# A change to a kernel

A Trainium2 kernel in raw Bass. Each change is traced through the code before it is run; then its result is given, and at the end why.

## The inputs

The reference program's inputs, by name, type and shape:

~~~text
x: float32 [4, 256, 256]
ctx_1024: float32 [4, 256, 128]
L0_attn_wq: float32 [256, 256]
L0_attn_wk: float32 [256, 64]
L0_attn_wv: float32 [256, 64]
L0_attn_wo: float32 [256, 256]
L0_xattn_Wq: float32 [128, 128]
L0_xattn_bq: float32 [128]
L0_xattn_Wk: float32 [128, 128]
L0_xattn_bk: float32 [128]
L0_ffn_Wr: float32 [8, 256]
L0_ffn_Wg: float32 [8, 176, 256]
L0_ffn_Wu: float32 [8, 176, 256]
L0_ffn_Wd: float32 [8, 256, 176]
L0_ffn_Wsg: float32 [352, 256]
L0_ffn_Wsu: float32 [352, 256]
L0_ffn_Wsd: float32 [256, 352]
~~~

## The kernel

This version passes the check below. Parts that the changes do not touch are left out, as marked.

~~~python
from contextlib import ExitStack
import numpy as np
import concourse.bass as bass
from concourse import mybir
F32 = mybir.dt.float32
F32R = mybir.dt.float32r
BF16 = mybir.dt.bfloat16
ACT = mybir.ActivationFunctionType
ALU = mybir.AluOpType
AX_X = mybir.AxisListType.X
P = 128
B, T, D = 4, 256, 256
TC = T // P
DC = D // P
NH, NKV, HD = 32, 8, 8
REP = NH // NKV
CTX = 128
E, FE, FS = 8, 176, 352
F = E * FE + FS
NCH = -(-F // P)
FN = [min(P, F - c * P) for c in range(NCH)]
HALF = 512
NHALF = B * T // HALF
WRING = 6
WOWN = 3
EPS = 1e-5
MASKED = -3e38
SCALE = float(HD) ** -0.5
COMBOS = [(0, 0), (0, 1), (1, 0), (1, 1), (0, 2), (2, 0)]
MROW = len(COMBOS) * HD
GUW = 2 * DC * P
WW = GUW + D
NW = E + 1
RING = 6
SU = 24
EARLY = WRING
STEP = [(c, h) for h in range(NHALF) for c in range(EARLY)] + [(c, h) for c in range(EARLY, NCH) for h in range(NHALF)]
STEPS = len(STEP)
def program_order():
    placed = []
    def put(base, *stages):
        placed.extend((base + pos, len(placed) + k, name, b, u) for k, (pos, name, b, u) in enumerate(stages))
    def finish(base, c):
        put(base, (0.5, "times_v", c, 3), (1.5, "times_v", c, 4), (2.5, "times_v", c, 5), (3.5, "TIMES_V", c, 1),
            (3.7, "turn", c, 0), (4.7, "TURN", c, 0), (5.7, "turn", c, 1), (6.7, "TURN", c, 1),
            (8.2, "flip_y", c, 0), (9.2, "FLIP_Y", c, 0), (10.2, "wo", c, 0), (11.2, "NORM1", c, 0), (12.6, "NORM1", c, 1))
    def finish2(base, c):
        put(base, (15.7, "flip_x1", c, 0), (16.7, "FLIP_X1", c, 0), (17.7, "xm", c, 0), (18.7, "NORM2", c, 0),
            (20.1, "NORM2", c, 1), (24.5, "flip_x2", c, 0), (25.3, "FLIP_X2", c, 0),
            (27.0, "logits", c, 0), (27.5, "LOGITS", c, 0))
    put(-100, (0, "proj", 0, 0), (1, "PROJ", 0, 0), (2, "turn_v", 0, 0), (3, "TURN_V", 0, 0))
    put(-50, *[(u, "mx", 0, u) for u in range(SU)], (4, "proj", 1, 0), (5, "PROJ", 1, 0))
    put(-25, (0, "route", 0, 0), (0.1, "ROUTE", 0, 0))
    for b in range(B):
        base = 100 * b
        put(base, *[(u, "at", b, u) for u in range(SU)], (14.4, "times_v", b, 0), (15.4, "times_v", b, 1),
            (16.4, "times_v", b, 2), (18.2, "TIMES_V", b, 0))
        if b + 1 < B:
            m0, mr = (0.3, 0.9) if b == 0 else (9.3, 0.5)
            put(base, *[(m0 + mr * u, "mx", b + 1, u) for u in range(SU)], (21, "turn_v", b + 1, 0), (21.8, "TURN_V", b + 1, 0),
                (m0 + mr * 23 + 1.3, "route", b + 1, 0), (m0 + mr * 23 + 1.7, "ROUTE", b + 1, 0))
        if b + 2 < B:
            put(base, (23.3, "proj", b + 2, 0), (23.6, "PROJ", b + 2, 0))
        put(base, (12.2, "xa_qk", b, 0), (13.2, "XA_QK", b, 0), (14, "xa_energy", b, 0), (14.8, "XA_ENERGY", b, 0), (16.2, "XA_SCALE", b, 0),
            (19.5, "xa_flip", b, 0), (20.5, "XA_FLIP", b, 0))
        if b >= 1:
            finish(base, b - 1)
            if b < B - 1:
                finish2(base, b - 1)
        if b >= 2:
            put(base, (3.0, "turn_gate", b - 2, 0), (3.4, "TURN_GATE", b - 2, 0))
        if b < WOWN:
            put(base, (24.9, "WEIGHTS", b, 0))
    base = 100 * B
    c, d = B - 2, B - 1
    put(base, (-1.3, "flip_x1", c, 0), (-1.2, "FLIP_X1", c, 0),
        (-1.1, "times_v", d, 3), (-1.1, "times_v", d, 4), (-1.1, "times_v", d, 5), (-0.6, "TIMES_V", d, 1),
        (-0.5, "open", 0, 0), (0.2, "WEIGHTS", 3, 0), (3.2, "WEIGHTS", 4, 0), (6.2, "WEIGHTS", 5, 0),
        (0.5, "turn", d, 0), (1.0, "TURN", d, 0), (1.5, "turn", d, 1), (1.9, "TURN", d, 1),
        (2.5, "xm", c, 0), (3.0, "NORM2", c, 0), (3.5, "flip_y", d, 0), (4.0, "FLIP_Y", d, 0), (4.3, "NORM2", c, 1),
        (5.1, "wo", d, 0), (5.5, "NORM1", d, 0), (6.0, "flip_x2", c, 0), (6.4, "FLIP_X2", c, 0), (6.8, "NORM1", d, 1),
        (7.1, "logits", c, 0), (7.5, "LOGITS", c, 0), (8.5, "flip_x1", d, 0), (9.1, "FLIP_X1", d, 0),
        (10.1, "xm", d, 0), (10.5, "NORM2", d, 0), (11.8, "NORM2", d, 1), (12.1, "turn_gate", c, 0), (12.5, "TURN_GATE", c, 0),
        (13.8, "flip_x2", d, 0), (14.5, "FLIP_X2", d, 0), (15.5, "logits", d, 0), (16.1, "LOGITS", d, 0),
        (20.1, "turn_gate", d, 0), (20.4, "TURN_GATE", d, 0), (3 * EARLY + 6.6, "open", 1, 0))
    for n in range(STEPS):
        put(base, (3 * n, "gate_up", n, 0), (3 * n + 1, "gate_up", n, 1), (3 * n + 1.6, "SILU", n, 0), (3 * n + 1.8, "PROD", n, 0),
            (3 * n + 5, "spread", n, 0), (3 * n + 5.3, "HID", n, 0), (3 * n + 5.4, "HID_HI", n, 0), (3 * n + 5.5, "HID_LO", n, 0),
            (3 * n + 8.1, "down", n, 0))
    for c in range(WRING, NCH):
        put(base, (3 * STEP.index((c - WRING, NHALF - 1)) + 9.5, "WEIGHTS", c, 0))
    put(base, (3 * (STEPS - 1) + 5.9, "LAST_NORM", 0, 0), (3 * (STEPS - 1) + 8.6, "LAST_NORM", 1, 0))
    return [x[2:] for x in sorted(placed)]
def build_layer(nc, x_tok, x_T, ctx_T, w_qkv, w_o, xa_w, xa_b, w_r, w_ffn,
                c_ident, c_identb, c_mask, c_sel, c_lower, out):
    with ExitStack() as ctx:
        def sb(name, shape, dt=F32):
            return ctx.enter_context(nc.sbuf_tensor(name, shape, dt))
        def sem(name):
            return ctx.enter_context(nc.semaphore(name))
# ... lines 101 to 119 left out
        KT = [sb(f"KT{i}", [P, NKV, T], BF16) for i in range(2)]
        V = [sb(f"V{i}", [P, TC, NKV, 32]) for i in range(2)]
        negmax = sb("negmax", [P, TC, NH])
        rest_m = sb("rest_m", [P, TC, NH])
        ones = sb("ones", [3, NKV * T], BF16)
        part_m = sb("part_m", [P, TC, 3, NH], BF16)
        mrow = sb("mrow", [3 * NH, T], BF16)
        oT = sb("oT", [P, 2, TC, 512])
        rden = sb("rden", [P, REP * 4])
        y = sb("y", [P, TC, D])
        yT = sb("yT", [P, DC, T])
# ... lines 131 to 141 left out
        xae = sb("xae", [P, TC, T])
        xal = sb("xal", [P, TC])
        xar = sb("xar", [P, TC])
        attT = [sb(f"attT{i}", [P, TC, T]) for i in range(2)]
        x2 = sb("x2", [P, B * TC, D])
        x2T_hi = sb("x2T_hi", [P, DC, B * T], F32R)
        x2T_lo = sb("x2T_lo", [P, DC, B * T], F32R)
        lmax = sb("lmax", [P, TC])
        lexp = sb("lexp", [P, TC, E])
        lsum = sb("lsum", [P, TC])
        score = sb("score", [P, TC, E])
        above = sb("above", [P, TC, E, E])
        equal = sb("equal", [P, TC, E, E])
        lsub = sb("lsub", [P, TC, E])
        rank = sb("rank", [P, TC, E])
        gatew = sb("gatew", [P, TC, NW])
        rest_g = sb("rest_g", [P, TC, NW])
        part_g = sb("part_g", [P, TC, 3, NW], BF16)
        gateT = sb("gateT", [3 * NW, B * T], BF16)
        w_in = sb("w_in", [P, 2, WW])
        w_hi = [sb(f"w_hi{i}", [P, WW], F32R) for i in range(WOWN)]
        w_lo = [sb(f"w_lo{i}", [P, WW], F32R) for i in range(WOWN)]
        zero = sb("zero", [P, 512], BF16)
        with ExitStack() as attention:
            probs = attention.enter_context(nc.sbuf_tensor("probs", [P, RING, 3, 512], F32))
            QT = [attention.enter_context(nc.sbuf_tensor(f"QT{i}", [P, NH, T], BF16)) for i in range(2)]
# ... lines 168 to 175 left out
        bank = [ctx.enter_context(nc.psum_tensor(f"bank{i}", [P, 512], F32)) for i in range(8)]
        ST = bank[0:2]
        SQ = bank[2:4]
        PV = bank[4:6]
        M0, M1 = bank[6:8]
        GU = [(bank[4], bank[5]) if n % 2 == 0 else (bank[2], bank[3]) if n < EARLY else (M0, M1) for n in range(STEPS)]
# ... lines 182 to 187 left out
        ld_w = [sem(f"ld_w{i}") for i in range(2)]
        init_v = sem("init_v")
        init_p = sem("init_p")
        init_qt = sem("init_qt")
# ... lines 192 to 196 left out
        v_done = sem("v_done")
        mid_done = sem("mid_done")
        parts_done = sem("parts_done")
        qk_rows = [sem(f"qk_rows{i}") for i in range(2)]
        sq_done = sem("sq_done")
        max_done = sem("max_done")
        mparts_done = sem("mparts_done")
        mT_done = sem("mT_done")
        mrow_done = sem("mrow_done")
        m_rows = sem("m_rows")
        st_done = sem("st_done")
        exp_done = sem("exp_done")
        causal_done = sem("causal_done")
        pv_done = sem("pv_done")
        oT_done = sem("oT_done")
        ot_done = sem("ot_done")
        y_done = sem("y_done")
        yt_done = sem("yt_done")
        yT_done = sem("yT_done")
# ... lines 216 to 236 left out
        lg_done = sem("lg_done")
        lsub_done = sem("lsub_done")
        lexp_done = sem("lexp_done")
        gparts_done = sem("gparts_done")
        gT_done = sem("gT_done")
# ... lines 242 to 255 left out
        order = program_order()
        def write(stages):
            for name, b, u in order:
                if name in stages:
                    stages[name](b, u)
        ROWS = 16 * 2 * len(COMBOS)
        block = ctx.enter_context(nc.Block())
        @block.sync
        def _(sp):
            def load(dst, src, s):
                sp.dma_start(dst, src).then_inc(s, 16)
            def load_xT(b):
                load(xT_s[:, b % 2], x_T[:, :, b * T:(b + 1) * T], ld_xT[b])
            def load_ctxT(b):
                load(ctxT_s[:, b % 2], ctx_T[:, b * T:(b + 1) * T], ld_ctxT[b])
            load(wqkv_s[:], w_qkv, ld["wqkv"])
            load_xT(0)
            load(identb[:], c_identb, ld["identb"])
            load(mask[:], c_mask, ld["mask"])
            load(ident[:], c_ident, ld["ident"])
            load_xT(1)
            load(xaw_s[:], xa_w, ld["xaw"])
            load_ctxT(0)
            load(xab_s[:], xa_b, ld["xab"])
            load_ctxT(1)
            load(wr_s[:], w_r, ld["wr"])
            def rows(b):
                i = b % 2
                if b < 2:
                    sp.wait_ge(init_qt, 1)
                    sp.wait_ge(init_p, b + 2 + (b > 0))
                    sp.dma_start(KT[i][MROW:MROW + 3, :, :], ones[:]).then_inc(ones_rows, 16)
                else:
                    sp.wait_ge(st_done, SU * (b - 1))
                for part, ready in enumerate((hi_done, mid_done, parts_done)):
                    sp.wait_ge(ready, 2 * (b + 1))
                    for c, (pq, pk) in enumerate(COMBOS):
                        r = slice(HD * c, HD * (c + 1))
                        if pk == part:
                            sp.dma_start(KT[i][r, :, :], part_k[64:, pk, :]).then_inc(qk_rows[i], 16)
                        if pq == part:
                            sp.dma_start(QT[i][r, :, :], part_q[:, pq, :]).then_inc(qk_rows[i], 16)
                if b == 0:
                    for c in range(2):
                        load(w_in[:, c], w_ffn[c], ld_w[c])
                    load(x_s[:], x_tok, ld["x"])
                    load(wo_s[:], w_o, ld["wo"])
                    load(lower[:], c_lower, ld["lower"])
                    load(sel[:], c_sel, ld["sel"])
            def max_rows(b):
                sp.wait_ge(mrow_done, b + 1)
                sp.dma_start(QT[b % 2][MROW:MROW + 3, :, :], mrow[:]).then_inc(m_rows, 16)
                if b + 2 < B:
                    load_xT(b + 2)
                if 1 <= b < B - 1:
                    sp.wait_ge(xqk_done, b)
                    load_ctxT(b + 1)
            def weights(c):
                if c + 2 < NCH:
                    sp.wait_ge(whi_done, c + 1)
                    sp.wait_ge(wlo_done, c + 1)
                    load(w_in[:, c % 2], w_ffn[c + 2], ld_w[c % 2])
            def store(h):
                sp.wait_ge(out_done, h + 1)
                sp.dma_start(out[h], x_s[:, 2 * TC * h:2 * TC * (h + 1), :]).then_inc(stored, 16)
            write({"PROJ": lambda b, u: rows(b), "ROUTE": lambda b, u: max_rows(b),
                   "WEIGHTS": lambda c, u: weights(c), "LAST_NORM": lambda h, u: store(h)})
            sp.wait_ge(stored, 16 * NHALF)
        @block.tensor
        def _(pe):
            readers = {"M0": [], "M1": []}
            def take(name, *read_by):
                for s, value in readers[name]:
                    pe.wait_ge(s, value)
                readers[name] = list(read_by)
            def proj(b, u):
                if b == 0:
                    pe.wait_ge(ld["wqkv"], 16)
                pe.wait_ge(ld_xT[b], 16)
                take("M0", (parts_done, 2 * b + 1))
                take("M1", (vT_done, b + 1), (parts_done, 2 * (b + 1)))
                xT = xT_s[:, b % 2]
                for dst, w0 in ((M0[:, 0:T], 0), (M0[:, T:2 * T], P), (M1[:, 0:T], 2 * P)):
                    for c in range(DC):
                        last = pe.matmul(dst, wqkv_s[:, c, w0:w0 + P], xT[:, c, :], start=(c == 0), stop=(c == DC - 1))
                last.then_inc(proj_done, 1)
            def turn_v(b, u):
                pe.wait_ge(vT_done, b + 1)
                if b == 0:
                    pe.wait_ge(ld["ident"], 16)
                take("M1", (v_done, b + 1))
                for t in range(TC):
                    last = pe.transpose(M1[:, t * 64:(t + 1) * 64], vT[:, t * P:(t + 1) * P], ident[0:64, 0:64])
                last.then_inc(vt_done, 1)
            def mx(b, u):
                i = b % 2
                n = SU * b + u
                if u == 0:
                    pe.wait_ge(qk_rows[i], ROWS * (b // 2 + 1))
                    if b == 0:
                        pe.wait_ge(ld["mask"], 16)
                        pe.wait_ge(ld["identb"], 16)
                if n >= 2:
                    pe.wait_ge(max_done, n - 1)
                o = SQ[n % 2]
                if u < 8:
                    pe.matmul(o[:, :], identb[:], mask[:, :, :], start=True, stop=False, skip_group_check=True)
                    for h in range(4):
                        last = pe.matmul(o[:, h * P:(h + 1) * P], QT[i][0:MROW, 4 * u + h, 0:P], KT[i][0:MROW, u, 0:P],
                                         start=False, stop=True, skip_group_check=True)
                else:
                    h0 = 2 * (u - 8)
                    ov = o[:, :].rearrange("p (h k) -> p h k", h=2)
                    pe.matmul(ov[:, :, P:T], identb[:], mask[:, 0:2, :], start=True, stop=False,
                              skip_group_check=True)
                    for h in range(2):
                        last = pe.matmul(ov[:, h, :], QT[i][0:MROW, h0 + h, P:T], KT[i][0:MROW, h0 // REP, :],
                                         start=False, stop=True, skip_group_check=True)
                last.then_inc(sq_done, 1)
            def route(b, u):
                pe.wait_ge(mparts_done, b + 1)
                take("M0", (mrow_done, b + 1))
                for q in range(TC):
                    last = pe.transpose(M0b[0:3 * NH, q * P:(q + 1) * P],
                                        part_m[:, q, :, :].rearrange("p a h -> p (a h)"), identb[:])
                last.then_inc(mT_done, 1)
            TILES = ((0, 0), (0, 1), (1, 1))
            def at(b, u):
                i = b % 2
                g, (kc, q) = u // 3, TILES[u % 3]
                n = SU * b + u
                if u == 0:
                    pe.wait_ge(m_rows, 16 * (b + 1))
                    if b == 0:
                        pe.wait_ge(ones_rows, 32)
                if n >= 2:
                    pe.wait_ge(exp_done, n - 1)
                pe.matmul(ST[n % 2][:, :], KT[i][:, g, kc * P:(kc + 1) * P],
                          QT[i][:, REP * g:REP * (g + 1), q * P:(q + 1) * P], start=True, stop=True).then_inc(st_done, 1)
            def times_v(b, u):
                quad, k3 = divmod(u, 3)
# ... lines 397 to 411 left out
            def turn(b, quad):
                pe.wait_ge(oT_done, 2 * b + quad + 1)
                for q in range(TC):
                    take(("M0", "M1")[q], (y_done, 4 * b + 2 * quad + q + 1))
                    for h in range(REP):
                        last = pe.transpose((M0, M1)[q][:, h * P:(h + 1) * P], oT[:, quad, q, h * P:(h + 1) * P], ident[:])
                    last.then_inc(ot_done, 1)
            def flip(src):
                for c in range(DC):
                    for q in range(TC):
                        last = pe.transpose(M0[:, c * T + q * P:c * T + (q + 1) * P], src[:, q, c * P:(c + 1) * P], ident[:])
                return last
            def times(lhsT, rhs):
                for q in range(TC):
                    for c in range(DC):
                        last = pe.matmul(M1[:, q * D:(q + 1) * D], lhsT[:, c, q * P:(q + 1) * P], rhs[:, c, :],
                                         start=(c == 0), stop=(c == DC - 1))
                return last
            def flip_y(b, u):
                pe.wait_ge(y_done, 4 * (b + 1))
                take("M0", (yT_done, b + 1))
                flip(y).then_inc(yt_done, 1)
            def wo(b, u):
                pe.wait_ge(yT_done, b + 1)
                if b == 0:
                    pe.wait_ge(ld["wo"], 16)
                take("M1", (res1_done, b + 1))
                times(yT, wo_s).then_inc(wo_done, 1)
            def flip_x1(b, u):
                pe.wait_ge(x1_done, b + 1)
                take("M0", (x1T_done, b + 1))
                flip(x1).then_inc(x1t_done, 1)
            def xm(b, u):
                pe.wait_ge(x1T_done, b + 1)
                pe.wait_ge(attT_done, b + 1)
                take("M1", (res2_done, b + 1))
                times(x1T, attT[b % 2]).then_inc(xm_done, 1)
            def flip_x2(b, u):
                pe.wait_ge(x2_done, b + 1)
                take("M0", (x2hi_done, b + 1), (x2lo_done, b + 1))
                flip(x2[:, b * TC:(b + 1) * TC, :]).then_inc(x2t_done, 1)
            def logits(b, u):
                pe.wait_ge(x2hi_done, b + 1)
                pe.wait_ge(x2lo_done, b + 1)
                if b == 0:
                    pe.wait_ge(wr_done, 2)
                take("M1", (lsub_done, b + 1))
                for q in range(TC):
                    tok = slice(b * T + q * P, b * T + (q + 1) * P)
                    n = 0
                    for xs, ws in ((x2T_hi, wr_hi), (x2T_hi, wr_lo), (x2T_lo, wr_hi)):
                        for c in range(DC):
                            last = pe.matmul(M1[:, q * E:(q + 1) * E], xs[:, c, tok], ws[:, c, :],
                                             start=(n == 0), stop=(n == 5))
                            n += 1
                last.then_inc(lg_done, 1)
            def turn_gate(b, u):
                pe.wait_ge(gparts_done, b + 1)
                take("M0", (gateT_done, b + 1))
                for q in range(TC):
                    last = pe.transpose(M0b[0:3 * NW, q * P:(q + 1) * P],
                                        part_g[:, q, :, :].rearrange("p a e -> p (a e)"), identb[:])
                last.then_inc(gT_done, 1)
            def xa_qk(b, u):
                pe.wait_ge(ld_ctxT[b], 16)
                if b == 0:
                    pe.wait_ge(ld["xaw"], 16)
                take("M0", (xqk_sb, 2 * (b + 1)))
                for j in range(2):
                    last = pe.matmul(M0[:, j * T:(j + 1) * T], xaw_s[:, j, :], ctxT_s[:, b % 2, :], start=True, stop=True)
                last.then_inc(xqk_done, 1)
            def xa_energy(b, u):
                pe.wait_ge(xqk_sb, 2 * (b + 1))
                take("M1", (xexp_done, 2 * (b + 1)))
                for r in range(TC):
                    last = pe.matmul(M1[:, r * T:(r + 1) * T], xaqk[:, 0, r * P:(r + 1) * P], xaqk[:, 1, :],
                                     start=True, stop=True)
                last.then_inc(xen_done, 1)
            def xa_flip(b, u):
                pe.wait_ge(xatt_done, 2 * (b + 1))
                take("M0", (attT_done, b + 1))
                flip(xae).then_inc(xat_done, 1)
            def open_sums(h, u):
                if h == 0:
                    pe.wait_ge(exp_done, SU * B)
                else:
                    pe.wait_ge(hid_done, EARLY)
                for k in range(2 * h, 2 * h + 2):
                    pe.matmul(bank[k][:, :], zero[:, 0:P], zero[:, :], start=True, stop=False, skip_group_check=True)
            def gate_up(n, j):
# ... lines 502 to 504 left out
                if j == 0:
# ... lines 506 to 510 left out
                    if n == 1:
                        pe.wait_ge(max_done, SU * B)
                    if n == EARLY:
                        pe.wait_ge(x2hi_done, B)
# ... lines 515 to 528 left out
            def spread(n, u):
                c, half = STEP[n]
                fn = FN[c]
                if n == 0:
                    pe.wait_ge(ld["sel"], 16)
                    pe.wait_ge(gateT_done, B // 2)
                if n == EARLY:
                    pe.wait_ge(gateT_done, B)
                pe.wait_ge(silu_done, n + 1)
                pe.matmul(GU[n][0][0:fn, :], sel[:, c * P:c * P + fn],
                          gateT[:, half * HALF:(half + 1) * HALF], start=True, stop=True).then_inc(spread_done, 1)
            def down(n, u):
                c, half = STEP[n]
                fn = FN[c]
                pe.wait_ge(hhi_done, n + 1)
                pe.wait_ge(hlo_done, n + 1)
                for t4 in range(HALF // P):
                    t = half * (HALF // P) + t4
                    for hs, ws in ((h_hi, w_hi), (h_hi, w_lo), (h_lo, w_hi)):
                        last = pe.matmul(bank[t // 2][:, (t % 2) * D:(t % 2 + 1) * D], hs[n % 2][0:fn, t4 * P:(t4 + 1) * P],
                                         ws[c % WRING][0:fn, GUW:WW],
                                         start=False, stop=False, skip_group_check=True)
                last.then_inc(down_done, 1)
# ... lines 552 to 556 left out
        def _(act):
            def copy(dst, src):
                return nc.scalar.activation(dst, src, ACT.Copy)
            def proj(b, u):
                act.wait_ge(proj_done, b + 1)
                if b >= 1:
                    act.wait_ge(qk_rows[(b - 1) % 2], ROWS * ((b - 1) // 2 + 1))
                copy(part_q[:, 0, :], M0[:, :]).then_inc(hi_done, 1)
                copy(part_k[64:, 0, :], M1[64:, 0:T]).then_inc(hi_done, 1)
                if b >= 1:
                    act.wait_ge(vt_done, b)
                copy(vT[:], M1[0:64, 0:T]).then_inc(vT_done, 1)
            def turn_v(b, u):
                act.wait_ge(vt_done, b + 1)
                if b == 0:
                    act.wait_ge(init_v, 4)
                if b >= 2:
                    act.wait_ge(pv_done, 2 * (b - 1))
                copy(V[b % 2][:, :, :, 0:HD],
                     M1[:, 0:TC * 64].rearrange("p (t g d) -> p t g d", t=TC, g=NKV)).then_inc(v_done, 1)
            def route(b, u):
                act.wait_ge(mT_done, b + 1)
                if b >= 1:
                    act.wait_ge(m_rows, 16 * b)
                copy(mrow[:], M0b[0:3 * NH, 0:T]).then_inc(mrow_done, 1)
            def at(b, u):
                g, k = u // 3, u % 3
                n = SU * b + u
                slot = 8 * b + g
                if k == 0 and slot >= RING:
                    act.wait_ge(pv_done, (slot - RING) // 4 + 1)
                act.wait_ge(st_done, n + 1)
                nc.scalar.activation(probs[:, slot % RING, k, :], ST[n % 2][:, :], ACT.Exp,
                                     scale=SCALE).then_inc(exp_done, 1)
            def take_out(b, quad):
                act.wait_ge(pv_done, 2 * b + quad + 1)
                if b >= 1:
                    act.wait_ge(ot_done, 4 * b - 2 + 2 * quad)
                copy(oT[:, quad, 0, :], PV[0][:, :])
                copy(oT[:, quad, 1, :], PV[1][:, :]).then_inc(oT_done, 1)
            def flip_y(b, u):
                act.wait_ge(yt_done, b + 1)
                if b >= 1:
                    act.wait_ge(wo_done, b)
                copy(yT[:, :, :].rearrange("p c t -> p (c t)"), M0[:, :]).then_inc(yT_done, 1)
            def flip_x1(b, u):
                act.wait_ge(x1t_done, b + 1)
                if b >= 1:
                    act.wait_ge(xm_done, b)
                copy(x1T[:, :, :].rearrange("p c t -> p (c t)"), M0[:, :]).then_inc(x1T_done, 1)
            def flip_x2(b, u):
                act.wait_ge(x2t_done, b + 1)
                copy(x2T_hi[:, :, b * T:(b + 1) * T], M0[:, :].rearrange("p (c t) -> p c t", c=DC)).then_inc(x2hi_done, 1)
            def logits(b, u):
                act.wait_ge(lsub_done, b + 1)
                nc.scalar.activation(lexp[:], lsub[:], ACT.Exp).then_inc(lexp_done, 1)
            def turn_gate(b, u):
                act.wait_ge(gT_done, b + 1)
                copy(gateT[:, b * T:(b + 1) * T], M0b[0:3 * NW, 0:T]).then_inc(gateT_done, 1)
            def xa_energy(b, u):
                act.wait_ge(xmax_done, b + 1)
                if b >= 1:
                    act.wait_ge(xat_done, b)
                for r in range(TC):
                    nc.scalar.activation(xae[:, r, :], M1[:, r * T:(r + 1) * T], ACT.Exp, bias=xam[:, r:r + 1],
                                         accum_out=xal[:, r:r + 1]).then_inc(xexp_done, 1)
            def xa_flip(b, u):
                act.wait_ge(xat_done, b + 1)
                if b >= 2:
                    act.wait_ge(xm_done, b - 1)
                copy(attT[b % 2][:, :, :].rearrange("p c t -> p (c t)"), M0[:, :]).then_inc(attT_done, 1)
            def silu(n, u):
                fn = FN[STEP[n][0]]
                act.wait_ge(gu_done, 2 * n + 1)
                if n == 0:
                    act.wait_ge(pv_done, 2 * B)
                if n >= 2:
                    act.wait_ge(prod_done, n - 1)
                nc.scalar.activation(sg[n % 2][0:fn, :], GU[n][0][0:fn, :], ACT.Silu).then_inc(silu_done, 1)
            def hidden_hi(n, u):
                fn = FN[STEP[n][0]]
                act.wait_ge(hid_done, n + 1)
                if n >= 2:
                    act.wait_ge(down_done, n - 1)
                copy(h_hi[n % 2][0:fn, :], hid[n % 2][0:fn, :]).then_inc(hhi_done, 1)
            write({"PROJ": proj, "TURN_V": turn_v, "ROUTE": route, "at": at, "TIMES_V": take_out, "FLIP_Y": flip_y,
                   "FLIP_X1": flip_x1, "FLIP_X2": flip_x2, "LOGITS": logits, "TURN_GATE": turn_gate,
                   "XA_ENERGY": xa_energy, "XA_FLIP": xa_flip, "SILU": silu, "HID_HI": hidden_hi})
        @block.vector
        def _(v):
            ve = nc.vector
            own = [0]
            def step(ins):
                own[0] += 1
                return ins.then_inc(dve, 1)
            def settle():
                v.wait_ge(dve, own[0])
            ve.memset(QT[0][:, :, :].rearrange("p a b -> p (a b)").bitcast(F32), 0.0).then_inc(init_qt, 1)
            ve.memset(zero[:], 0.0).then_inc(init_v, 1)
            ve.memset(mhalf[:], -0.5).then_inc(init_v, 1)
            for i in range(2):
                step(ve.memset(V[i][:], 0.0))
            settle()
            for i in range(2):
                ve.memset(V[i][:, :, :, HD:HD + 1], 1.0).then_inc(init_v, 1)
            ve.memset(gatew[:, :, E:NW], 1.0).then_inc(init_v, 1)
            def proj(b, u):
                v.wait_ge(hi_done, 2 * (b + 1))
                if b >= 1:
                    v.wait_ge(parts_done, 2 * b)
                step(ve.tensor_tensor(rest_q, M0[:, :], part_q[:, 0, :], ALU.subtract))
                v.wait_ge(vT_done, b + 1)
                step(ve.tensor_tensor(rest_k[64:, :], M1[64:, 0:T], part_k[64:, 0, :], ALU.subtract))
                settle()
                ve.tensor_copy(part_q[:, 1, :], rest_q).then_inc(mid_done, 1)
                ve.tensor_copy(part_k[64:, 1, :], rest_k[64:, :]).then_inc(mid_done, 1)
                v.wait_ge(mid_done, 2 * (b + 1))
                ve.tensor_tensor(part_q[:, 2, :], rest_q, part_q[:, 1, :], ALU.subtract).then_inc(parts_done, 1)
                ve.tensor_tensor(part_k[64:, 2, :], rest_k[64:, :], part_k[64:, 1, :], ALU.subtract).then_inc(parts_done, 1)
                v.wait_ge(parts_done, 2 * (b + 1))
            def mx(b, u):
                n = SU * b + u
                v.wait_ge(sq_done, n + 1)
                if u < 8:
                    o, src = negmax[:, 0, 4 * u:4 * u + 4], SQ[n % 2][:, :].rearrange("p (h k) -> p h k", h=4)
                else:
                    h0 = 2 * (u - 8)
                    o, src = negmax[:, 1, h0:h0 + 2], SQ[n % 2][:, :].rearrange("p (h k) -> p h k", h=2)
                ve.tensor_reduce(o, src, AX_X, ALU.max, negate=True).then_inc(max_done, 1)
            def route(b, u):
                v.wait_ge(max_done, SU * (b + 1))
                if b >= 1:
                    v.wait_ge(mT_done, b)
                    v.wait_ge(mparts_done, b)
                step(ve.tensor_copy(part_m[:, :, 0, :], negmax[:]))
                settle()
                step(ve.tensor_tensor(rest_m[:], negmax[:], part_m[:, :, 0, :], ALU.subtract))
                settle()
                step(ve.tensor_copy(part_m[:, :, 1, :], rest_m[:]))
                settle()
                ve.tensor_tensor(part_m[:, :, 2, :], rest_m[:], part_m[:, :, 1, :], ALU.subtract).then_inc(mparts_done, 1)
            def normalise(b, quad):
                for q in range(TC):
                    n = 4 * b + 2 * quad + q
                    v.wait_ge(ot_done, n + 1)
                    m = (M0, M1)[q][:, :].rearrange("p (h j c) -> p h j c", h=REP, j=4)
                    if n:
                        v.wait_ge(y_done, n)
                    step(ve.reciprocal(rden[:, :].rearrange("p (h j) -> p h j", h=REP), m[:, :, :, HD]))
                    settle()
                    if b >= 1:
                        v.wait_ge(yt_done, b)
                    o = y[:, q, quad * P:(quad + 1) * P].rearrange("p (j h d) -> p h j d", j=4, h=REP)
                    den = rden[:, :].rearrange("p (h j o) -> p h j o", h=REP, o=1).to_broadcast([P, REP, 4, HD])
                    ve.tensor_tensor(o, m[:, :, :, 0:HD], den, ALU.mult).then_inc(y_done, 1)
            norms = [0]
            def statistics(src, tiles):
                for q in range(tiles):
                    step(ve.bn_stats(stat[:, q, :], src[:, q, :]))
                settle()
                for q in range(tiles):
                    step(ve.bn_aggr(mv[:, q, :], stat[:, q, :]))
                settle()
                ve.tensor_scalar(veps[:, 0:tiles], mv[:, 0:tiles, 1], EPS, None, ALU.add).then_inc(var_done, 1)
                norms[0] += 1
            def apply_norm(dst, src, tiles, done, value):
                v.wait_ge(rstd_done, norms[0])
                for q in range(tiles):
                    last = ve.tensor_scalar(dst[:, q, :], src[:, q, :], mv[:, q, 0:1], rstd[:, q:q + 1],
                                            ALU.subtract, ALU.mult)
                    if q < tiles - 1:
                        step(last)
                last.then_inc(done, 1)
                settle()
                v.wait_ge(done, value)
            def residual(dst, m, x, done):
                ve.tensor_tensor(dst[:, :, :].rearrange("p q d -> p (q d)"), m,
                                 x.rearrange("p q d -> p (q d)"), ALU.add).then_inc(done, 1)
            def norm1(b, part):
                if part == 0:
                    if b == 0:
                        v.wait_ge(ld["x"], 16)
                    v.wait_ge(wo_done, b + 1)
                    residual(res, M1[:, :], x_s[:, b * TC:(b + 1) * TC, :], res1_done)
                    v.wait_ge(res1_done, b + 1)
                    statistics(res, TC)
                else:
                    if b >= 1:
                        v.wait_ge(x1t_done, b)
                    apply_norm(x1, res, TC, x1_done, b + 1)
            def norm2(b, part):
                if part == 0:
                    v.wait_ge(xm_done, b + 1)
                    residual(res, M1[:, :], x1[:, :, :], res2_done)
                    v.wait_ge(res2_done, b + 1)
                    statistics(res, TC)
                else:
                    apply_norm(x2[:, b * TC:(b + 1) * TC, :], res, TC, x2_done, b + 1)
            def flip_x2(b, u):
                v.wait_ge(x2hi_done, b + 1)
                ve.tensor_tensor(x2T_lo[:, :, b * T:(b + 1) * T], M0[:, :].rearrange("p (c t) -> p c t", c=DC),
                                 x2T_hi[:, :, b * T:(b + 1) * T].bitcast(F32), ALU.subtract).then_inc(x2lo_done, 1)
            def router(b, u):
                v.wait_ge(lg_done, b + 1)
                logits = M1[:, 0:TC * E].rearrange("p (q e) -> p q e", q=TC)
                per = lambda a: a[:, :].rearrange("p (q o) -> p q o", o=1).to_broadcast([P, TC, E])
                step(ve.tensor_reduce(lmax[:], logits, AX_X, ALU.max))
                settle()
                ve.tensor_tensor(lsub[:], logits, per(lmax), ALU.subtract).then_inc(lsub_done, 1)
                v.wait_ge(lexp_done, b + 1)
                step(ve.tensor_reduce(lsum[:], lexp[:], AX_X, ALU.add))
                settle()
                step(ve.reciprocal(lsum[:], lsum[:]))
                settle()
                step(ve.tensor_tensor(score[:], lexp[:], per(lsum), ALU.mult))
                settle()
                if b == 0:
                    v.wait_ge(ld["lower"], 16)
                for q in range(TC):
                    mine = score[:, q, :].rearrange("p (e o) -> p e o", o=1).to_broadcast([P, E, E])
                    other = score[:, q, :].rearrange("p (o j) -> p o j", o=1).to_broadcast([P, E, E])
                    step(ve.tensor_tensor(above[:, q], other, mine, ALU.is_gt))
                    step(ve.tensor_tensor(equal[:, q], other, mine, ALU.is_equal))
# ... lines 780 to 784 left out
                settle()
                step(ve.tensor_reduce(rank[:], above[:], AX_X, ALU.add))
                settle()
                step(ve.scalar_tensor_tensor(gatew[:, :, 0:E], rank[:], 2.0, score[:], ALU.is_lt, ALU.mult))
                settle()
                if b >= 1:
                    v.wait_ge(gT_done, b)
                    v.wait_ge(gparts_done, b)
                if b == 0:
                    v.wait_ge(init_v, 5)
                step(ve.tensor_copy(part_g[:, :, 0, :], gatew[:]))
                settle()
                step(ve.tensor_tensor(rest_g[:], gatew[:], part_g[:, :, 0, :], ALU.subtract))
                settle()
                step(ve.tensor_copy(part_g[:, :, 1, :], rest_g[:]))
                settle()
                ve.tensor_tensor(part_g[:, :, 2, :], rest_g[:], part_g[:, :, 1, :], ALU.subtract).then_inc(gparts_done, 1)
            def xa_qk(b, u):
                if b == 0:
# ... lines 804 to 814 left out
            def xa_energy(b, u):
                v.wait_ge(xen_done, b + 1)
                if b >= 1:
                    v.wait_ge(xexp_done, 2 * b)
                    v.wait_ge(xatt_done, 2 * b)
                ve.tensor_reduce(xam[:], M1[:, :].rearrange("p (r k) -> p r k", r=TC), AX_X, ALU.max,
                                 negate=True).then_inc(xmax_done, 1)
            def xa_scale(b, u):
                v.wait_ge(xexp_done, 2 * (b + 1))
                step(ve.reciprocal(xar[:], xal[:]))
                settle()
                for r in range(TC):
                    ve.tensor_scalar(xae[:, r, :], xae[:, r, :], xar[:, r:r + 1], None, ALU.mult).then_inc(xatt_done, 1)
            def weights_hi(c, u):
                v.wait_ge(ld_w[c % 2], 16 * (c // 2 + 1))
                if c == WOWN:
                    v.wait_ge(pv_done, 2 * B)
                if c >= WRING:
                    v.wait_ge(down_done, STEP.index((c - WRING, NHALF - 1)) + 1)
                ve.tensor_copy(w_hi[c % WRING][:], w_in[:, c % 2]).then_inc(whi_done, 1)
            def product(n, u):
                fn = FN[STEP[n][0]]
                v.wait_ge(silu_done, n + 1)
                v.wait_ge(gu_done, 2 * (n + 1))
                if n >= 2:
                    v.wait_ge(hid_done, n - 1)
                ve.tensor_tensor(gu[n % 2][0:fn, :], GU[n][1][0:fn, :], sg[n % 2][0:fn, :], ALU.mult).then_inc(prod_done, 1)
            def hidden(n, u):
                fn = FN[STEP[n][0]]
                v.wait_ge(prod_done, n + 1)
                v.wait_ge(spread_done, n + 1)
                if n >= 2:
                    v.wait_ge(hhi_done, n - 1)
                    v.wait_ge(hlo_done, n - 1)
                ve.tensor_tensor(hid[n % 2][0:fn, :], GU[n][0][0:fn, :], gu[n % 2][0:fn, :], ALU.mult).then_inc(hid_done, 1)
            def last_norm(h, u):
                v.wait_ge(down_done, STEP.index((NCH - 1, h)) + 1)
                for k in range(2):
                    b = 2 * h + k
                    step(ve.tensor_tensor(res_l[:, k * TC:(k + 1) * TC, :].rearrange("p q d -> p (q d)"), bank[b][:, :],
                                          x2[:, b * TC:(b + 1) * TC, :].rearrange("p q d -> p (q d)"), ALU.add))
                settle()
                statistics(res_l, 2 * TC)
                apply_norm(x_s[:, 2 * TC * h:2 * TC * (h + 1), :], res_l, 2 * TC, out_done, h + 1)
            write({"PROJ": proj, "mx": mx, "ROUTE": route, "TURN": normalise, "NORM1": norm1, "NORM2": norm2,
                   "FLIP_X2": flip_x2, "LOGITS": router, "XA_QK": xa_qk, "XA_ENERGY": xa_energy, "XA_SCALE": xa_scale,
                   "WEIGHTS": weights_hi, "PROD": product, "HID": hidden, "LAST_NORM": last_norm})
        @block.gpsimd
        def _(pool):
            gp = nc.gpsimd
            gp.memset(ones[:], 1.0).then_inc(init_p, 1)
            for tile in (KT[0], KT[1], QT[1]):
                gp.memset(tile[:, :, :].rearrange("p a b -> p (a b)").bitcast(F32), 0.0).then_inc(init_p, 1)
            norms = [0]
            def rsqrt(tiles):
                if norms[0] == 0:
                    pool.wait_ge(init_v, 2)
                norms[0] += 1
                pool.wait_ge(var_done, norms[0])
                gp.tensor_tensor(rstd[:, 0:tiles], veps[:, 0:tiles], mhalf[:, 0:tiles], ALU.pow).then_inc(rstd_done, 1)
            def at(b, u):
                if u % 3 == 1:
                    return
                pool.wait_ge(exp_done, SU * b + u + 1)
                t = probs[:, (8 * b + u // 3) % RING, u % 3, :].rearrange("p (h q) -> p h q", h=REP)
                gp.affine_select(out=t, in_=t, compare_op=ALU.is_ge, fill=0.0, base=0,
                                 pattern=[[0, REP], [1, P]], channel_multiplier=-1).then_inc(causal_done, 1)
            def norm(b, part):
                if part == 0:
                    rsqrt(TC)
            def weights_lo(c, u):
                pool.wait_ge(whi_done, c + 1)
                gp.tensor_tensor(w_lo[c % WRING][:], w_in[:, c % 2], w_hi[c % WRING][:].bitcast(F32),
                                 ALU.subtract).then_inc(wlo_done, 1)
            def hidden_lo(n, u):
                fn = FN[STEP[n][0]]
                pool.wait_ge(hhi_done, n + 1)
                if n >= 2:
                    pool.wait_ge(down_done, n - 1)
                gp.tensor_tensor(h_lo[n % 2][0:fn, :], hid[n % 2][0:fn, :], h_hi[n % 2][0:fn, :].bitcast(F32),
                                 ALU.subtract).then_inc(hlo_done, 1)
            write({"at": at, "NORM1": norm, "NORM2": norm, "WEIGHTS": weights_lo, "HID_LO": hidden_lo,
                   "LAST_NORM": lambda h, u: rsqrt(2 * TC)})
def constants():
    bf = np.dtype("bfloat16")
    ident = np.eye(P, dtype=np.float32)
    later = np.arange(P)[None, :] > np.arange(P)[:, None]
    mask = np.repeat(np.where(later, MASKED, 0.0)[:, None, :], REP, axis=1).astype(bf)
    sel = np.zeros((3, NW, NCH * P), np.float32)
    for f in range(F):
        sel[:, min(f // FE, E), f] = 1.0
    lower = np.tile(np.tril(np.ones((E, E), np.float32), -1), (P, 1, 1))
    return {"c_ident": ident, "c_identb": ident.astype(bf), "c_mask": mask,
            "c_sel": sel.reshape(3 * NW, NCH * P).astype(bf), "c_lower": lower}
def rows(a, chunks):
    return np.ascontiguousarray(a.reshape(chunks, P, -1).transpose(1, 0, 2))
def kernel(**inputs):
    from concourse import bacc
    from concourse.bass_utils import run_bass_kernel_spmd
    a = {k: np.asarray(v) for k, v in inputs.items()}
    x = a["x"].reshape(B * T, D)
    wq = a["L0_attn_wq"].reshape(D, NH // 2, 2, HD).transpose(0, 2, 3, 1).reshape(D, NH * HD)
    wk = a["L0_attn_wk"].reshape(D, NKV, HD).transpose(0, 2, 1).reshape(D, NKV * HD)
    gate, up = (np.concatenate([a[n].reshape(E * FE, D), a[m]]).T for n, m in (("L0_ffn_Wg", "L0_ffn_Wsg"), ("L0_ffn_Wu", "L0_ffn_Wsu")))
    down = np.concatenate([a["L0_ffn_Wd"].transpose(0, 2, 1).reshape(E * FE, D), a["L0_ffn_Wsd"].T])
    w_ffn = np.zeros((NCH, P, WW), np.float32)
    for c, fn in enumerate(FN):
        f = slice(c * P, c * P + fn)
# ... lines 923 to 939 left out
    args = [nc.dram_tensor(n, v.shape, mybir.dt.from_np(v.dtype), kind="ExternalInput").ap() for n, v in arrays.items()]
    out = nc.dram_tensor("out", (NHALF, P, HALF // P, D), F32, kind="ExternalOutput").ap()
# ... lines 942 to 945 left out
~~~

## The check

Each version is built for the chip and then run in the instruction-level simulator with its race detector on. The run must end, and the outputs must be finite and agree with the reference within bounds. A version can fail by a data race, a semaphore race, a deadlock, NaN or inf, wrong values, a read of memory that it has not written, or a refusal by the build. The simulator fills memory that was never written with NaN and refuses most reads of bytes that still belong to an earlier tile. The race detector takes semaphore waits and drains, with what follows from them, as order. Queue order serves between TensorE's matmuls and transposes, except in the row-tile case below; on another engine it does not order a compute instruction's write after an earlier compute instruction's read, whatever the distance. It also counts as data races, when nothing orders them, two engines on one PSUM bank and 32-partition quadrant, reads included; two matmuls from different row tiles of one tiling mode into one bank and quadrant; and two Pool instructions in which different Q7 cores both read or both write the same 16 partitions, the cores being counted from each operand's start partition. A wait on an engine's compute instruction covers its earlier compute instructions. Most reads of SBUF or PSUM bytes last written under another tensor's name are refused, padding included.

## Change 1, to the kernel above

~~~diff
--- before.py
+++ after.py
@@ -32,10 +32,12 @@
 WW = GUW + D
 NW = E + 1
 RING = 6
+WARM = 14
 SU = 24
 EARLY = WRING
 STEP = [(c, h) for h in range(NHALF) for c in range(EARLY)] + [(c, h) for c in range(EARLY, NCH) for h in range(NHALF)]
 STEPS = len(STEP)
+AHEAD = 6
 def program_order():
     placed = []
     def put(base, *stages):
@@ -46,21 +48,22 @@
             (8.2, "flip_y", c, 0), (9.2, "FLIP_Y", c, 0), (10.2, "wo", c, 0), (11.2, "NORM1", c, 0), (12.6, "NORM1", c, 1))
     def finish2(base, c):
         put(base, (15.7, "flip_x1", c, 0), (16.7, "FLIP_X1", c, 0), (17.7, "xm", c, 0), (18.7, "NORM2", c, 0),
-            (20.1, "NORM2", c, 1), (24.5, "flip_x2", c, 0), (25.3, "FLIP_X2", c, 0),
+            (20.1, "NORM2", c, 1), (25.1, "flip_x2", c, 0), (25.9, "FLIP_X2", c, 0),
             (27.0, "logits", c, 0), (27.5, "LOGITS", c, 0))
     put(-100, (0, "proj", 0, 0), (1, "PROJ", 0, 0), (2, "turn_v", 0, 0), (3, "TURN_V", 0, 0))
     put(-50, *[(u, "mx", 0, u) for u in range(SU)], (4, "proj", 1, 0), (5, "PROJ", 1, 0))
-    put(-25, (0, "route", 0, 0), (0.1, "ROUTE", 0, 0))
+    put(-25, (0, "MAX_PARTS", 0, 0), (3.5, "route", 0, 0), (3.6, "ROUTE", 0, 0), *[(1 + u, "mx", 1, u) for u in range(AHEAD)])
     for b in range(B):
         base = 100 * b
         put(base, *[(u, "at", b, u) for u in range(SU)], (14.4, "times_v", b, 0), (15.4, "times_v", b, 1),
             (16.4, "times_v", b, 2), (18.2, "TIMES_V", b, 0))
         if b + 1 < B:
-            m0, mr = (0.3, 0.9) if b == 0 else (9.3, 0.5)
-            put(base, *[(m0 + mr * u, "mx", b + 1, u) for u in range(SU)], (21, "turn_v", b + 1, 0), (21.8, "TURN_V", b + 1, 0),
-                (m0 + mr * 23 + 1.3, "route", b + 1, 0), (m0 + mr * 23 + 1.7, "ROUTE", b + 1, 0))
+            m0, mr = (0.3 - AHEAD, 0.9) if b == 0 else (9.3, 0.5)
+            put(base, *[(m0 + mr * u, "mx", b + 1, u) for u in range(AHEAD if b == 0 else 0, SU)], (21, "turn_v", b + 1, 0), (21.8, "TURN_V", b + 1, 0),
+                (m0 + mr * 23 + 0.1, "MAX_PARTS", b + 1, 0),
+                (m0 + mr * 23 + 2.2, "route", b + 1, 0), (m0 + mr * 23 + 2.3, "ROUTE", b + 1, 0))
         if b + 2 < B:
-            put(base, (23.3, "proj", b + 2, 0), (23.6, "PROJ", b + 2, 0))
+            put(base, (24.2, "proj", b + 2, 0), (24.4, "PROJ", b + 2, 0))
         put(base, (12.2, "xa_qk", b, 0), (13.2, "XA_QK", b, 0), (14, "xa_energy", b, 0), (14.8, "XA_ENERGY", b, 0), (16.2, "XA_SCALE", b, 0),
             (19.5, "xa_flip", b, 0), (20.5, "XA_FLIP", b, 0))
         if b >= 1:
@@ -148,6 +151,7 @@
         x2T_lo = sb("x2T_lo", [P, DC, B * T], F32R)
         lmax = sb("lmax", [P, TC])
         lexp = sb("lexp", [P, TC, E])
+        euler = sb("euler", [P, TC, E])
         lsum = sb("lsum", [P, TC])
         score = sb("score", [P, TC, E])
         above = sb("above", [P, TC, E, E])
@@ -203,6 +207,7 @@
         mparts_done = sem("mparts_done")
         mT_done = sem("mT_done")
         mrow_done = sem("mrow_done")
+        m_zero = sem("m_zero")
         m_rows = sem("m_rows")
         st_done = sem("st_done")
         exp_done = sem("exp_done")
@@ -287,6 +292,9 @@
                     sp.dma_start(KT[i][MROW:MROW + 3, :, :], ones[:]).then_inc(ones_rows, 16)
                 else:
                     sp.wait_ge(st_done, SU * (b - 1))
+                    sp.dma_start(QT[i][MROW:MROW + 3, :, :].rearrange("p a b -> p (a b)").rearrange("p (r n) -> p r n", n=512),
+                                 zero[0:3, :].rearrange("p (o n) -> p o n", o=1).to_broadcast([3, NH * T // 512, 512])
+                                 ).then_inc(m_zero, 16)
                 for part, ready in enumerate((hi_done, mid_done, parts_done)):
                     sp.wait_ge(ready, 2 * (b + 1))
                     for c, (pq, pk) in enumerate(COMBOS):
@@ -351,7 +359,13 @@
                 i = b % 2
                 n = SU * b + u
                 if u == 0:
+                    if b == 0:
+                        pe.wait_ge(init_v, 1)
+                        for _ in range(WARM):
+                            pe.matmul(SQ[0][:, :], zero[:, 0:P], zero[:, :], start=True, stop=True)
                     pe.wait_ge(qk_rows[i], ROWS * (b // 2 + 1))
+                    if b >= 2:
+                        pe.wait_ge(m_zero, 16 * (b - 1))
                     if b == 0:
                         pe.wait_ge(ld["mask"], 16)
                         pe.wait_ge(ld["identb"], 16)
@@ -361,7 +375,7 @@
                 if u < 8:
                     pe.matmul(o[:, :], identb[:], mask[:, :, :], start=True, stop=False, skip_group_check=True)
                     for h in range(4):
-                        last = pe.matmul(o[:, h * P:(h + 1) * P], QT[i][0:MROW, 4 * u + h, 0:P], KT[i][0:MROW, u, 0:P],
+                        last = pe.matmul(o[:, h * P:(h + 1) * P], QT[i][:, 4 * u + h, 0:P], KT[i][:, u, 0:P],
                                          start=False, stop=True, skip_group_check=True)
                 else:
                     h0 = 2 * (u - 8)
@@ -369,7 +383,7 @@
                     pe.matmul(ov[:, :, P:T], identb[:], mask[:, 0:2, :], start=True, stop=False,
                               skip_group_check=True)
                     for h in range(2):
-                        last = pe.matmul(ov[:, h, :], QT[i][0:MROW, h0 + h, P:T], KT[i][0:MROW, h0 // REP, :],
+                        last = pe.matmul(ov[:, h, :], QT[i][:, h0 + h, P:T], KT[i][:, h0 // REP, :],
                                          start=False, stop=True, skip_group_check=True)
                 last.then_inc(sq_done, 1)
             def route(b, u):
@@ -607,9 +621,6 @@
             def flip_x2(b, u):
                 act.wait_ge(x2t_done, b + 1)
                 copy(x2T_hi[:, :, b * T:(b + 1) * T], M0[:, :].rearrange("p (c t) -> p c t", c=DC)).then_inc(x2hi_done, 1)
-            def logits(b, u):
-                act.wait_ge(lsub_done, b + 1)
-                nc.scalar.activation(lexp[:], lsub[:], ACT.Exp).then_inc(lexp_done, 1)
             def turn_gate(b, u):
                 act.wait_ge(gT_done, b + 1)
                 copy(gateT[:, b * T:(b + 1) * T], M0b[0:3 * NW, 0:T]).then_inc(gateT_done, 1)
@@ -640,7 +651,7 @@
                     act.wait_ge(down_done, n - 1)
                 copy(h_hi[n % 2][0:fn, :], hid[n % 2][0:fn, :]).then_inc(hhi_done, 1)
             write({"PROJ": proj, "TURN_V": turn_v, "ROUTE": route, "at": at, "TIMES_V": take_out, "FLIP_Y": flip_y,
-                   "FLIP_X1": flip_x1, "FLIP_X2": flip_x2, "LOGITS": logits, "TURN_GATE": turn_gate,
+                   "FLIP_X1": flip_x1, "FLIP_X2": flip_x2, "TURN_GATE": turn_gate,
                    "XA_ENERGY": xa_energy, "XA_FLIP": xa_flip, "SILU": silu, "HID_HI": hidden_hi})
         @block.vector
         def _(v):
@@ -659,6 +670,7 @@
             settle()
             for i in range(2):
                 ve.memset(V[i][:, :, :, HD:HD + 1], 1.0).then_inc(init_v, 1)
+            ve.memset(euler[:], float(np.e)).then_inc(init_v, 1)
             ve.memset(gatew[:, :, E:NW], 1.0).then_inc(init_v, 1)
             def proj(b, u):
                 v.wait_ge(hi_done, 2 * (b + 1))
@@ -683,7 +695,7 @@
                     h0 = 2 * (u - 8)
                     o, src = negmax[:, 1, h0:h0 + 2], SQ[n % 2][:, :].rearrange("p (h k) -> p h k", h=2)
                 ve.tensor_reduce(o, src, AX_X, ALU.max, negate=True).then_inc(max_done, 1)
-            def route(b, u):
+            def max_parts(b, u):
                 v.wait_ge(max_done, SU * (b + 1))
                 if b >= 1:
                     v.wait_ge(mT_done, b)
@@ -791,7 +803,7 @@
                     v.wait_ge(gT_done, b)
                     v.wait_ge(gparts_done, b)
                 if b == 0:
-                    v.wait_ge(init_v, 5)
+                    v.wait_ge(init_v, 6)
                 step(ve.tensor_copy(part_g[:, :, 0, :], gatew[:]))
                 settle()
                 step(ve.tensor_tensor(rest_g[:], gatew[:], part_g[:, :, 0, :], ALU.subtract))
@@ -856,7 +868,7 @@
                 settle()
                 statistics(res_l, 2 * TC)
                 apply_norm(x_s[:, 2 * TC * h:2 * TC * (h + 1), :], res_l, 2 * TC, out_done, h + 1)
-            write({"PROJ": proj, "mx": mx, "ROUTE": route, "TURN": normalise, "NORM1": norm1, "NORM2": norm2,
+            write({"PROJ": proj, "mx": mx, "MAX_PARTS": max_parts, "TURN": normalise, "NORM1": norm1, "NORM2": norm2,
                    "FLIP_X2": flip_x2, "LOGITS": router, "XA_QK": xa_qk, "XA_ENERGY": xa_energy, "XA_SCALE": xa_scale,
                    "WEIGHTS": weights_hi, "PROD": product, "HID": hidden, "LAST_NORM": last_norm})
         @block.gpsimd
@@ -882,6 +894,11 @@
             def norm(b, part):
                 if part == 0:
                     rsqrt(TC)
+            def logits(b, u):
+                if b == 0:
+                    pool.wait_ge(init_v, 5)
+                pool.wait_ge(lsub_done, b + 1)
+                gp.tensor_tensor(lexp[:], euler[:], lsub[:], ALU.pow).then_inc(lexp_done, 1)
             def weights_lo(c, u):
                 pool.wait_ge(whi_done, c + 1)
                 gp.tensor_tensor(w_lo[c % WRING][:], w_in[:, c % 2], w_hi[c % WRING][:].bitcast(F32),
@@ -893,7 +910,7 @@
                     pool.wait_ge(down_done, n - 1)
                 gp.tensor_tensor(h_lo[n % 2][0:fn, :], hid[n % 2][0:fn, :], h_hi[n % 2][0:fn, :].bitcast(F32),
                                  ALU.subtract).then_inc(hlo_done, 1)
-            write({"at": at, "NORM1": norm, "NORM2": norm, "WEIGHTS": weights_lo, "HID_LO": hidden_lo,
+            write({"at": at, "NORM1": norm, "NORM2": norm, "LOGITS": logits, "WEIGHTS": weights_lo, "HID_LO": hidden_lo,
                    "LAST_NORM": lambda h, u: rsqrt(2 * TC)})
 def constants():
     bf = np.dtype("bfloat16")
~~~

### Trace

1. Hunks in order.
- Constants `WARM = 14` and `AHEAD = 6`.
- `program_order`: `MAX_PARTS` is split from `ROUTE`, six `mx(1, u)` move ahead of `at(0, 0)`, and `route`, `proj` and `flip_x2` shift.
- New SBUF tensor `euler` and semaphore `m_zero`.
- `rows(b)` for b >= 2 gains a DMA of zeros into `QT[i][MROW:MROW + 3]`.
- `mx` gains 14 warm-up matmuls on `SQ[0]` (bank 2), an `m_zero` wait, and operands over all 128 partitions of `QT` and `KT` instead of `0:MROW`, with MROW = 48.
- ACT loses `logits`; Pool gains it as a `pow`.
- DVE gains the `euler` memset, the `init_v` wait of 5 becomes 6, and `route` is renamed `max_parts`.

2. Order: can the split deadlock? DVE runs `MAX_PARTS(0)` at -25, then `mx(1, 0)` at -24. On PE, `mx(1, 0..2)` sit at -24..-22 and `route(0)` at -21.5. `mx(1, 0)` waits `qk_rows[1]`, fed by `rows(1)` at -45 from `PROJ` 1 at -45; neither needs `route(0)`. For b = 0, `mx(1, 6)` lands at -5.7 + 5.4 = -0.3, after -19 and before `at(0, 0)`. `mx(1, 23)` is at 15.0, `MAX_PARTS` 15.1, `route` 17.2. For b >= 1 they are 20.8, 20.9 and 23.0, with `proj` at 24.2 after `ROUTE` at 23.1. SP still meets `ROUTE` (23.1) before `PROJ` (24.4). Each consumer stays behind its producer, and no cycle appears.

3. M0 and M1 readers: `take` is recorded in PE's own issue order, so a moved `route`, `proj` or `flip_x2` waits for whichever reader set was left before it. For b = 1, `proj(3)` at 124.2 leaves `parts_done`, and `flip_x2` at 125.1 waits for it. The shifts carry their waits with them.

4. Warm-up: `pe.wait_ge(init_v, 1)` covers `ve.memset(zero[:], 0.0)`, the first `init_v` increment. The 14 matmuls write bank 2 from the same array position, before any DVE read, since that read waits `sq_done`. The PSUM page of the Trainium skill says PSUM writes land in issue order. `mx(0, 0)` then opens with `start=True`, so the leftovers are overwritten.

5. `init_v` counts: zero 1, mhalf 2, V 3 and 4, `euler` 5, `gatew` 6. ACT waits 4 for V, Pool waits 2 for `mhalf` and 5 for `euler`, and the router waits 6. All match; every increment comes from DVE's queue.

6. Pool `logits`: `gp.tensor_tensor(lexp[:], euler[:], lsub[:], ALU.pow)` has SBUF operands only and equal [128, 2, 8] shapes. Is the write of `lexp` ordered after the router's reads for batch b - 1? Those reads are followed by `settle()` and come before the next `lsub_done`, which Pool awaits. Is the next `lsub` write behind Pool's read? DVE waits `lexp_done` b + 1 first. In the tail Pool meets `HID_LO(0)` at 405.5 and then `LOGITS` at 407.5, the same sequence as DVE's `HID` and `LOGITS`. Since e raised to a non-positive number is finite, the values hold.

7. Zeroing DMA: the destination [3, 8192] viewed as [3, 16, 512] matches a broadcast of 16 copies of 512. Is it ordered after `at(b - 2)` reads? `sp.wait_ge(st_done, SU * (b - 1))` gives 24 at b = 2 and 48 at b = 3, exactly the end of `at(b - 2)`. `at(0, 0)` waited `m_rows` 16, so the old max rows landed too. `zero` is ready, because PE awaited `init_v` before any `st_done`.

8. Can `m_zero` 16 be met by a mixture of two DMAs? The b = 3 DMA waits `st_done` 48, hence `at(1, 23)` at 123, which follows `mx(2, 0)` at 109.3 on PE and its wait of 16. The second DMA starts only after that wait has passed. `max_rows(2)` waits `mrow_done` 3, which follows all of `mx(2)` and so the zeros. This semaphore is clean.

9. Widened operands: partitions 48..127 of `QT` and `KT` are new reads in `mx`. Who writes them? `QT[0]` is zeroed by DVE (`init_qt`), `KT[0]`, `KT[1]` and `QT[1]` by Pool (`init_p` 2, 3, 4). SP awaits `init_qt` 1 and `init_p` 2 at b = 0 and 4 at b = 1 before issuing the row DMAs, and PE awaits those through `qk_rows[i]`. The memsets are ordered.

10. The other writer of `KT` rows 48..50 is `sp.dma_start(KT[i][MROW:MROW + 3, :, :], ones[:]).then_inc(ones_rows, 16)`, for b = 0 and 1. What orders it before `mx(0, 0)`, which now reads `KT[i][:, u, 0:P]`? PE has awaited `init_v` 1, `qk_rows[0]` at ROWS = 192, `ld["mask"]` and `ld["identb"]`. None of these is `ones_rows`; its printed wait is in `at`: `if b == 0: pe.wait_ge(ones_rows, 32)`. In PE's order `mx(0, 0..23)` is at -50..-27 and `mx(1, 0..6)` ends at -0.3, all before `at(0, 0)` at 0.

11. Could `qk_rows` imply the ones DMA? It is issued earlier from the same SP queue, but carries a different semaphore. The Trainium skill's page "DMA: Bandwidth & Descriptors" says two DMAs through the same engine are not ordered, and that completion is not FIFO per issuing engine. The ones DMA has outer dimension 3 and the row DMAs 8, so their engine sets differ as well. SP never waits `ones_rows` either. The write of `KT[0][48:51]` and the read by `mx(0, u)` are therefore unordered, and likewise `KT[1]` with the `mx(1, 0..6)` ahead of `at(0, 0)`. Before the change `0:MROW` stopped at row 47, so the two ranges did not meet.

12. Would values suffer? The matching `QT` rows are zero at that time, and `KT` holds 0 or 1 there, so the product is zero either way. That hides the fault numerically but leaves the two accesses without an order.

13. Weighing: `gate_up`, `times_v` and `xa_qk` are partly left out, but the whole of `mx`, `at` and SP's `rows` is printed. Schedule, `m_zero`, `init_v` and Pool `logits` all close. The one open item is the ones DMA against the widened `KT` read, present on every schedule by lack of a semaphore path. The forecast is a data race on `KT`; the remaining doubt is whether the detector lets the later row DMAs on SP's queue stand for the earlier one.

Verdict before the run: it fails with a data race (chance of passing: 15 in 100).

### Result

The version passed the check.

## Why change 1 passed

A near version deadlocked:

~~~text
DeadlockException: Deadlock detected!
simulate(): machine quiescent with 10 timeline(s) still parked — deadlock:
  Core 0: ACT waits for PE, PE waits for ACT.
  Core 0: ACT is stuck at I-2416 (EventSemaphore, just before kernel.py:572): mT_done (Sem138) is 2 and must be >= 3. PE I-825 (Matmult, kernel.py:392) would add 1, but comes 3 instructions after I-821, where PE is stuck; 1 more instruction would add to it.
  Core 0: PE is stuck at I-821 (Matmult, kernel.py:406): exp_done (Sem143) is 45 and must be >= 46. ACT I-2420 (Activation, kernel.py:602) would add 1, but comes 3 instructions after I-2416, where ACT is stuck; 50 more instructions would add to it.
[cut]
~~~

From that version to this one:

~~~diff
--- before.py
+++ after.py
@@ -53,5 +53,5 @@
     put(-100, (0, "proj", 0, 0), (1, "PROJ", 0, 0), (2, "turn_v", 0, 0), (3, "TURN_V", 0, 0))
     put(-50, *[(u, "mx", 0, u) for u in range(SU)], (4, "proj", 1, 0), (5, "PROJ", 1, 0))
-    put(-25, (0, "ROUTE", 0, 0), (3.5, "route", 0, 0), *[(1 + u, "mx", 1, u) for u in range(AHEAD)])
+    put(-25, (0, "MAX_PARTS", 0, 0), (3.5, "route", 0, 0), (3.6, "ROUTE", 0, 0), *[(1 + u, "mx", 1, u) for u in range(AHEAD)])
     for b in range(B):
         base = 100 * b
@@ -61,5 +61,6 @@
             m0, mr = (0.3 - AHEAD, 0.9) if b == 0 else (9.3, 0.5)
             put(base, *[(m0 + mr * u, "mx", b + 1, u) for u in range(AHEAD if b == 0 else 0, SU)], (21, "turn_v", b + 1, 0), (21.8, "TURN_V", b + 1, 0),
-                (m0 + mr * 23 + 0.1, "ROUTE", b + 1, 0), (m0 + mr * 23 + 2.2, "route", b + 1, 0))
+                (m0 + mr * 23 + 0.1, "MAX_PARTS", b + 1, 0),
+                (m0 + mr * 23 + 2.2, "route", b + 1, 0), (m0 + mr * 23 + 2.3, "ROUTE", b + 1, 0))
         if b + 2 < B:
             put(base, (24.2, "proj", b + 2, 0), (24.4, "PROJ", b + 2, 0))
@@ -695,5 +696,5 @@
                     o, src = negmax[:, 1, h0:h0 + 2], SQ[n % 2][:, :].rearrange("p (h k) -> p h k", h=2)
                 ve.tensor_reduce(o, src, AX_X, ALU.max, negate=True).then_inc(max_done, 1)
-            def route(b, u):
+            def max_parts(b, u):
                 v.wait_ge(max_done, SU * (b + 1))
                 if b >= 1:
@@ -868,5 +869,5 @@
                 statistics(res_l, 2 * TC)
                 apply_norm(x_s[:, 2 * TC * h:2 * TC * (h + 1), :], res_l, 2 * TC, out_done, h + 1)
-            write({"PROJ": proj, "mx": mx, "ROUTE": route, "TURN": normalise, "NORM1": norm1, "NORM2": norm2,
+            write({"PROJ": proj, "mx": mx, "MAX_PARTS": max_parts, "TURN": normalise, "NORM1": norm1, "NORM2": norm2,
                    "FLIP_X2": flip_x2, "LOGITS": router, "XA_QK": xa_qk, "XA_ENERGY": xa_energy, "XA_SCALE": xa_scale,
                    "WEIGHTS": weights_hi, "PROD": product, "HID": hidden, "LAST_NORM": last_norm})
~~~

The easiest place to break is the new read of `KT` rows 48 to 50 in `mx`, which PE guards with `qk_rows[i]`, not `ones_rows`. The rule is on the DMA skill page: a DMA uses the largest k up to 16 dividing both slowest dimensions, HWDGE takes the lowest-numbered engines, and each engine's increment lands after all its earlier writes. The ones DMA (3 partitions) gets k = 3. The later row DMAs (8 against 128 or 64) get k = 8, a set that contains those three. The full `ROWS` therefore covers the ones. How the detector drew this order is likely the same, but not shown.

The stage order is the other risk. In the near version ACT's `ROUTE` for batch 2 stood at 120.9, ahead of its `at(1, 21)` at 121, and waited `mT_done` 3. PE stood at `at(1, 23)`, needing `exp_done` 46, with 45 reached, and `route` came behind it. The message shows exactly these two waits. Now `(m0 + mr * 23 + 2.3, "ROUTE", b + 1, 0)` puts ACT's copy at 123.1, after `at(1, 23)`, while DVE keeps the early place as `MAX_PARTS`.

On a chip. No chip run of this version is shown, and a pass in the simulator leaves that open.

The trace in hindsight. Step 11 went wrong. It said "The ones DMA has outer dimension 3 and the row DMAs 8, so their engine sets differ as well" and assumed that differing sets leave the write uncovered. The shapes `KT[i][MROW:MROW + 3, :, :]` and `KT[i][r, :, :]`, with the page's choice of lowest-numbered engines and its strongly ordered increments, make the first set a subset of the second. The page's non-FIFO example is a later k = 1 DMA behind an earlier k = 16 one, the reverse case. Its rule against relying on one engine concerns a dependent DMA issued with no semaphore wait; here PE waits for the later DMAs' full count.

Step 12's closing claim that the two accesses have no order and step 13's forecast fall with it: a semaphore path exists. Step 10's list of waits and positions is correct. Step 2 reached the right answer but did not run `at(1, 21)` to `at(1, 23)` against `ROUTE`, the trip on which the near version stopped. Step 1 counts six `mx(1, u)` ahead of `at(0, 0)`; `mx(1, 6)` at -0.3 makes seven, as steps 2 and 10 have it. The rest of the recount holds.

To carry over. When a widened read relies on another DMA's semaphore on the same HWDGE queue, compute k for both: a later DMA whose engines include all the earlier one's covers it at full count. When a stage moves between `at` steps, list each engine's waits around its new place.
